# A change to a kernel

A Trainium2 kernel in Tile for eight cores. Each change is traced through the code before it is run; then its result is given, and at the end why.

## The inputs

From the reference program:

~~~python
kernel_name = 'mk_xattn_ffn_d1_seqx_r8_feebc7'
~~~

The reference program's inputs, by name, type and shape, before any split over the cores:

~~~text
x: bfloat16 [64, 128, 128]
ctx_768: bfloat16 [64, 77, 96]
L0_xattn_w_q: bfloat16 [128, 1024]
L0_xattn_w_kv: bfloat16 [96, 2048]
L0_xattn_w_out: bfloat16 [1024, 128]
L0_xattn_b_out: bfloat16 [128]
L0_ffn_router_w: bfloat16 [8, 128]
L0_ffn_w1: bfloat16 [8, 176, 128]
L0_ffn_w2: bfloat16 [8, 128, 176]
L0_ffn_w3: bfloat16 [8, 176, 128]
L0_ffn_sw1: bfloat16 [176, 128]
L0_ffn_sw2: bfloat16 [128, 176]
L0_ffn_sw3: bfloat16 [176, 128]
~~~

## The kernel

This version passes the check below.

~~~python
from contextlib import ExitStack
import concourse.bass as bass
from concourse import mybir
from concourse.masks import make_identity
AF = mybir.ActivationFunctionType
ALU = mybir.AluOpType
F32 = mybir.dt.float32
BF16 = mybir.dt.bfloat16
F16 = mybir.dt.float16
NB = 8
NPAIR = 4
P = 128
NK = 77
NH = 16
EPS = 1e-5
def input_shard_spec():
    ax = ("core_a", "core_b", "hbm")
    return {"x": (ax, None, None), "ctx_768": (ax, None, None)}
def kernel(tc, ins, outs):
    nc = tc.nc
    x, ctx = ins["x"], ins["ctx_768"]
    out = outs[0]
    wq, wkv, wout, bout = (ins["L0_xattn_" + n] for n in ("w_q", "w_kv", "w_out", "b_out"))
    rw, w1, w2, w3, sw1, sw2, sw3 = (
        ins["L0_ffn_" + n] for n in ("router_w", "w1", "w2", "w3", "sw1", "sw2", "sw3")
    )
    ET = mybir.EngineType
    with ExitStack() as st:
        cst = st.enter_context(tc.tile_pool(name="cst", bufs=1))
        wk = st.enter_context(tc.tile_pool(name="wk", bufs=2))
        ps = st.enter_context(tc.tile_pool(name="ps", bufs=6, space=bass.MemoryType.PSUM))
        st.enter_context(tc.manual_schedule(engines={ET.PE, ET.Activation, ET.DVE, ET.Pool, ET.SP}))
        def bank(dt=F32):
            return ps.tile([P, 512 if dt == F32 else 1024], dt, name="bank", tag="bank")
        x_sb = cst.tile([P, NPAIR, 2, P], BF16, name="x_sb")
        xv = x[:, :, :].rearrange("(a h) (q j) f -> a (h q) j f", h=2, j=2)
        nc.sync.dma_start(out=x_sb[:, 0, :, :], in_=xv[0])
        ctx_sb = cst.tile([P, 5, 96], BF16, name="ctx_sb")
        cflat = ctx[:, :, :].rearrange("b k f -> (b k) f")
        nc.scalar.dma_start(out=ctx_sb[:, 0:4, :], in_=cflat[0:512, :].rearrange("(t p) f -> p t f", p=P))
        wkv_sb = cst.tile([96, 2048], BF16, name="wkv_sb")
        nc.scalar.dma_start(out=wkv_sb[:], in_=wkv[:, :])
        nc.sync.dma_start(out=ctx_sb[0:104, 4, :], in_=cflat[512:616, :])
        wq_sb = cst.tile([P, 1024], BF16, name="wq_sb")
        nc.sync.dma_start(out=wq_sb[:], in_=wq[:, :])
        nc.sync.dma_start(out=x_sb[:, 1:4, :, :], in_=xv[1:4].rearrange("a p j f -> p a j f"))
        b_sb = cst.tile([P, P], BF16, name="b_sb")
        nc.sync.dma_start(out=b_sb[:], in_=bout[:].unsqueeze(0).broadcast_to([P, P]))
        wout_sb = cst.tile([P, 8, P], BF16, name="wout_sb")
        nc.sync.dma_start(out=wout_sb[:], in_=wout[:, :].rearrange("(c p) f -> p c f", p=P))
        rw_sb = cst.tile([8, P], BF16, name="rw_sb")
        nc.sync.dma_start(out=rw_sb[:], in_=rw[:, :])
        identb = cst.tile([P, P], BF16, name="identb")
        make_identity(nc, identb[:])
        mhalf = cst.tile([P, 2], F32, name="mhalf")
        nc.gpsimd.memset(mhalf[:], -0.5)
        V = cst.tile([NK, NB, NH, 65], BF16, name="V")
        nc.gpsimd.memset(V[:, :, :, 64:65], 1.0)
        identh = cst.tile([P, P], F16, name="identh")
        nc.vector.tensor_copy(identh[:], identb[:])
        def ln_stats(src, nm):
            stt = wk.tile([P, 2, 6], F32, name="st" + nm)
            mv = wk.tile([P, 2, 2], F32, name="mv" + nm)
            for j in range(2):
                nc.vector.bn_stats(stt[:, j, :], src[:, j, :])
            for j in range(2):
                nc.vector.bn_aggr(mv[:, j, :], stt[:, j, :])
            rs = wk.tile([P, 2], F32, name="rs" + nm)
            nc.gpsimd.tensor_scalar(rs[:], mv[:, :, 1], EPS, None, op0=ALU.add)
            nc.gpsimd.tensor_tensor(rs[:], rs[:], mhalf[:], op=ALU.pow)
            return mv, rs
        def ln_apply(src, dst, mr, eng):
            mv, rs = mr
            for j in range(2):
                eng.tensor_scalar(
                    dst[:, j, :], src[:, j, :], mv[:, j, 0:1], rs[:, j:j + 1], op0=ALU.subtract, op1=ALU.mult
                )
        xb = cst.tile([P, NPAIR, 2, P], F32, name="xb")
        QT = cst.tile([P, 8, NPAIR, 2, P], BF16, name="QT")
        KT = cst.tile([P, 8, 616], BF16, name="KT")
        ctxT = cst.tile([96, 640], BF16, name="ctxT")
        xns, xnTs, lns = {}, {}, {}
        def ctx_transpose():
            pt = bank(BF16)
            for t in range(5):
                n = P if t < 4 else 104
                nc.tensor.transpose(pt[0:96, t * P:t * P + n], ctx_sb[0:n, t, :], identb[0:n, 0:n])
            nc.vector.tensor_copy(ctxT[:, 0:616], pt[0:96, 0:616])
        def p_stats(a):
            lns[a] = ln_stats(x_sb[:, a, :, :], "1")
        def p_apply(a):
            xns[a] = wk.tile([P, 2, P], F16, name="xn")
            ln_apply(x_sb[:, a, :, :], xns[a], lns[a], nc.vector)
        def p_xb(a):
            nc.gpsimd.tensor_tensor(
                xb[:, a, :, :], x_sb[:, a, :, :], b_sb[:].unsqueeze(1).broadcast_to([P, 2, P]), op=ALU.add
            )
        def p_xT(a):
            pt = bank(F16)
            for j in range(2):
                nc.tensor.transpose(pt[:, j * P:(j + 1) * P], xns[a][:, j, :], identh[:])
            xnTs[a] = wk.tile([P, 2 * P], F16, name="xnT")
            nc.vector.tensor_copy(xnTs[a][:], pt[:, 0:2 * P])
        def p_k(a, c0, n, ev):
            pk = bank()
            for i in range(n):
                c = c0 + i
                nc.tensor.matmul(
                    pk[:, i * 154:(i + 1) * 154], lhsT=wkv_sb[:, c * P:(c + 1) * P],
                    rhs=ctxT[:, a * 154:(a + 1) * 154], start=True, stop=True,
                )
            ev(KT[:, c0:c0 + n, a * 154:(a + 1) * 154], pk[:, 0:n * 154].rearrange("p (c n) -> p c n", c=n))
        def p_q(a, c0, ev):
            pq = bank()
            for i in range(2):
                c = c0 + i
                nc.tensor.matmul(
                    pq[:, i * 256:(i + 1) * 256], lhsT=wq_sb[:, c * P:(c + 1) * P], rhs=xnTs[a][:], start=True, stop=True
                )
            ev(QT[:, c0:c0 + 2, a, :, :].rearrange("p c j n -> p c (j n)"), pq[:].rearrange("p (c n) -> p c n", c=2))
        def p_v(b, g, ev):
            pv = bank()
            nc.tensor.matmul(
                pv[0:NK, :], lhsT=ctxT[:, b * NK:(b + 1) * NK],
                rhs=wkv_sb[:, 1024 + g * 512:1024 + (g + 1) * 512], start=True, stop=True,
            )
            ev(V[:, b, g * 8:(g + 1) * 8, 0:64], pv[0:NK, :].rearrange("p (h d) -> p h d", h=8))
        act, dve = nc.scalar.copy, nc.vector.tensor_copy
        def kv_units(a):
            u = [lambda c0=c0, n=n, e=e: p_k(a, c0, n, e) for c0, n, e in ((0, 3, dve), (3, 3, dve), (6, 2, act))]
            u += [lambda b=b, g=g: p_v(b, g, act) for b in (2 * a, 2 * a + 1) for g in range(2)]
            return u
        def q_units(a):
            return [lambda c0=c0: p_q(a, c0, act) for c0 in range(0, 8, 2)]
        wn, wT = {}, {}
        for nm in ("1", "3"):
            wn[nm] = cst.tile([P, 13, P], BF16, name="wn" + nm)
            wT[nm] = cst.tile([P, 13, P], BF16, name="wT" + nm)
        w2n = cst.tile([P, 9, 176], BF16, name="w2n")
        w2T = cst.tile([P, 13, P], BF16, name="w2T")
        rwT = cst.tile([P, 8], BF16, name="rwT")
        def load_moe_weights():
            for nm, w, s in (("1", w1, sw1), ("3", w3, sw3)):
                nc.gpsimd.dma_start(
                    out=wn[nm][:, 0:11, :],
                    in_=w[:, :, :].rearrange("e i h -> (e i) h").rearrange("(p t) h -> p t h", t=11),
                )
                nc.gpsimd.dma_start(out=wn[nm][0:88, 11:13, :], in_=s[:, :].rearrange("(p t) h -> p t h", t=2))
            nc.gpsimd.dma_start(out=w2n[:, 0:8, :], in_=w2[:, :, :].rearrange("e f i -> f e i"))
            nc.gpsimd.dma_start(out=w2n[:, 8, :], in_=sw2[:, :])
        def w13_unit(nm, lo, hi):
            t = wT[nm]
            pt = bank(BF16)
            for k in range(lo, hi):
                n = P if k < 11 else 88
                nc.tensor.transpose(pt[:, (k - lo) * P:(k - lo) * P + n], wn[nm][0:n, k, :], identb[0:n, 0:n])
            pv = pt[:].rearrange("p (k n) -> p k n", n=P)
            if hi <= 11:
                dve(t[:, lo:hi, :], pv[:, 0:hi - lo, :])
            else:
                dve(t[:, lo:11, :], pv[:, 0:11 - lo, :])
                dve(t[:, 11:13, 0:88], pv[:, 11 - lo:13 - lo, 0:88])
        def w2_unit(lo, hi):
            w2f = w2n[:, 0:8, :].rearrange("f e i -> f (e i)")
            pt = bank(BF16)
            for k in range(lo, hi):
                o = pt[:, (k - lo) * P:(k - lo + 1) * P]
                if k < 11:
                    nc.tensor.transpose(o, w2f[:, k::11], identb[:])
                else:
                    nc.tensor.transpose(o[0:88, :], w2n[:, 8, k - 11::2], identb[:])
            pv = pt[:].rearrange("p (k n) -> p k n", n=P)
            if hi <= 11:
                dve(w2T[:, lo:hi, :], pv[:, 0:hi - lo, :])
            else:
                dve(w2T[:, lo:11, :], pv[:, 0:11 - lo, :])
                dve(w2T[0:88, 11:13, :], pv[0:88, 11 - lo:13 - lo, :])
        def rw_unit():
            pt = bank(BF16)
            nc.tensor.transpose(pt[:, 0:8], rw_sb[:], identb[0:8, 0:8])
            dve(rwT[:], pt[:, 0:8])
        w_units = [
            lambda nm=nm, lo=lo, hi=hi: w13_unit(nm, lo, hi) for nm in ("1", "3") for lo, hi in ((0, 8), (8, 13))
        ] + [lambda lo=lo, hi=hi: w2_unit(lo, hi) for lo, hi in ((0, 8), (8, 13))]
        x1 = cst.tile([P, NPAIR, 2, P], F32, name="x1")
        xn2T = cst.tile([P, NPAIR, 2, P], F16, name="xn2T")
        grep = cst.tile([P, NPAIR, 2, 8, 16], BF16, name="grep")
        PTs, ons, onTs, x2s = {}, {}, {}, {}
        def s_unit(b):
            a, half = b // 2, b % 2
            cols = slice(half * 64, half * 64 + 64)
            PT = PTs[b] = wk.tile([NK, 2, 2, 4, P], BF16, name="PT")
            sps = []
            for g in range(2):
                sp = [bank(), bank()]
                sps.append(sp)
                for jj in range(4):
                    for par in range(2):
                        c = g * 4 + jj
                        r = par * 64
                        nc.tensor.matmul(
                            sp[par][0:NK, jj * P:(jj + 1) * P].rearrange("p (j n) -> p j n", j=2),
                            lhsT=KT[r:r + 64, c, b * NK:(b + 1) * NK], rhs=QT[r:r + 64, c, a, :, cols],
                            start=True, stop=True,
                        )
            for g in range(2):
                for par in range(2):
                    nc.scalar.activation(
                        PT[:, g, par, :, :], sps[g][par][0:NK, :].rearrange("p (h n) -> p h n", h=4), AF.Exp, scale=0.125
                    )
        def o_unit(b, g):
            if g == 0:
                ons[b] = wk.tile([P, NH, 64], F16, name="on")
            PT, on = PTs[b], ons[b]
            po = pp.tile([P, 2, 512], F32, name="po", tag="po")
            for par in range(2):
                for jj in range(4):
                    nc.tensor.matmul(
                        po[:, par, jj * 65:(jj + 1) * 65], lhsT=PT[:, g, par, jj, :],
                        rhs=V[:, b, g * 8 + 2 * jj + par, :], start=True, stop=True,
                    )
            pov = po[:, :, 0:260].rearrange("p k (j n) -> p k j n", n=65)
            rc = wk.tile([P, 2, 4], F32, name="rc")
            nc.vector.reciprocal(rc[:], pov[:, :, :, 64])
            nc.vector.tensor_tensor(
                on[:, g * 8:(g + 1) * 8, :].rearrange("p (j k) n -> p k j n", k=2), pov[:, :, :, 0:64],
                rc[:].unsqueeze(3).broadcast_to([P, 2, 4, 64]), op=ALU.mult,
            )
        def t_unit(b):
            a, half = b // 2, b % 2
            if half == 0:
                onTs[a] = wk.tile([P, 8, 2, P], F16, name="onT")
            pt = bank(F16)
            for c in range(8):
                nc.tensor.transpose(
                    pt[:, c * P:(c + 1) * P], ons[b][:, 2 * c:2 * c + 2, :].rearrange("p h d -> p (h d)"), identh[:]
                )
            nc.vector.tensor_copy(
                onTs[a][:, :, :, half * 64:half * 64 + 64], pt[:].rearrange("p (c j n) -> p c j n", c=8, j=2)
            )
        def f1_unit(a):
            onT = onTs[a]
            pa = bank()
            for j in range(2):
                for c in range(8):
                    nc.tensor.matmul(
                        pa[:, j * P:(j + 1) * P], lhsT=onT[:, c, j, :], rhs=wout_sb[:, c, :], start=(c == 0), stop=(c == 7)
                    )
            nc.vector.tensor_tensor(
                x1[:, a, :, :], pa[:, 0:2 * P].rearrange("p (j f) -> p j f", j=2), xb[:, a, :, :], op=ALU.add
            )
            mr = ln_stats(x1[:, a, :, :], "2")
            x2s[a] = wk.tile([P, 2, P], F16, name="xn2")
            ln_apply(x1[:, a, :, :], x2s[a], mr, nc.gpsimd)
        def f2_unit(a):
            pt = bank(F16)
            for j in range(2):
                nc.tensor.transpose(pt[:, j * P:(j + 1) * P], x2s[a][:, j, :], identh[:])
            nc.vector.tensor_copy(xn2T[:, a, :, :], pt[:, 0:2 * P].rearrange("p (j n) -> p j n", j=2))
        def f3_unit(a):
            pl = bank()
            for j in range(2):
                nc.tensor.matmul(pl[:, j * 8:(j + 1) * 8], lhsT=xn2T[:, a, j, :], rhs=rwT[:], start=True, stop=True)
            lg = wk.tile([P, 2, 8], F32, name="lg")
            nc.vector.tensor_copy(lg[:], pl[:, 0:16].rearrange("p (j e) -> p j e", j=2))
            m8 = wk.tile([P, 2, 8], F32, name="m8")
            gt = wk.tile([P, 2, 8], F32, name="gt")
            for j in range(2):
                nc.vector.max(m8[:, j, :], lg[:, j, :])
            for j in range(2):
                nc.vector.scalar_tensor_tensor(
                    gt[:, j, :], lg[:, j, :], m8[:, j, 1:2], lg[:, j, :], op0=ALU.is_ge, op1=ALU.mult
                )
            nc.gpsimd.tensor_copy(
                grep[:, a, :, :, :].rearrange("p j e r -> p (j e) r"),
                gt[:].rearrange("p j e -> p (j e)").unsqueeze(2).broadcast_to([P, 16, 16]),
            )
        yo = cst.tile([P, NPAIR, 2, P], BF16, name="yo")
        G = cst.tile([P, 2, 512], BF16, name="G")
        hTs, pys, p3s, ss, sgs = {}, {}, {}, {}, {}
        def g_unit(q):
            pg = bank()
            for i in range(4):
                nc.tensor.matmul(
                    pg[:, i * P:(i + 1) * P], lhsT=grep[:, 2 * q + i // 2, i % 2, :, :].rearrange("p e r -> p (e r)"),
                    rhs=identb[:], start=True, stop=True,
                )
            nc.vector.tensor_copy(G[:, q, :], pg[:])
        def rows(k):
            return P if k < 11 else 88
        def h1_unit(q, k):
            n = rows(k)
            p1 = bank()
            rhs = xn2T[:, 2 * q:2 * q + 2, :, :].rearrange("p a j n -> p (a j n)")
            nc.tensor.matmul(p1[0:n, :], lhsT=wT["1"][:, k, 0:n], rhs=rhs, start=True, stop=True)
            s = ss[q, k] = wk.tile([P, 512], BF16, name="s", bufs=4)
            nc.scalar.activation(s[0:n, :], p1[0:n, :], AF.Silu)
        def h3_unit(q, k):
            n = rows(k)
            p3 = p3s[q, k] = bank()
            rhs = xn2T[:, 2 * q:2 * q + 2, :, :].rearrange("p a j n -> p (a j n)")
            nc.tensor.matmul(p3[0:n, :], lhsT=wT["3"][:, k, 0:n], rhs=rhs, start=True, stop=True)
        def gate_unit(q, k):
            if k >= 11:
                sgs[q, k] = ss[q, k]
                return
            sg = sgs[q, k] = wk.tile([P, 512], BF16, name="sg", bufs=4)
            (nc.gpsimd if k % 2 == 0 else nc.vector).tensor_tensor(sg[:], ss[q, k][:], G[:, q, :], op=ALU.mult)
        def mult_unit(q, k):
            n = rows(k)
            if k == 0:
                hTs[q] = wk.tile([P, 13, 512], BF16, name="hT")
            nc.vector.tensor_tensor(hTs[q][0:n, k, :], p3s[q, k][0:n, :], sgs[q, k][0:n, :], op=ALU.mult)
        def y_unit(q, k):
            n = rows(k)
            if k == 0:
                pys[q] = py.tile([P, 512], F32, name="py", tag="py")
            for i in range(4):
                nc.tensor.matmul(
                    pys[q][:, i * P:(i + 1) * P], lhsT=hTs[q][0:n, k, i * P:(i + 1) * P], rhs=w2T[0:n, k, :],
                    start=(k == 0 and i == 0), stop=(k == 12 and i == 3), skip_group_check=True,
                )
        def out_unit(q):
            nc.vector.tensor_tensor(
                yo[:, 2 * q:2 * q + 2, :, :].rearrange("p a j f -> p (a j f)"), pys[q][:],
                x1[:, 2 * q:2 * q + 2, :, :].rearrange("p a j f -> p (a j f)"), op=ALU.add,
            )
        def run(units):
            for u in units:
                u()
        with tc.tile_pool(name="pp", bufs=1, space=bass.MemoryType.PSUM) as pp:
            p_stats(0)
            ctx_transpose()
            p_apply(0)
            p_stats(1)
            kv = kv_units(0)
            run(kv[0:3])
            p_xT(0)
            p_apply(1)
            run(q_units(0))
            run(kv[3:])
            for a in range(NPAIR):
                p_xb(a)
            load_moe_weights()
            p_xT(1)
            fillers = {}
            for a in range(1, NPAIR):
                u = kv_units(a) + q_units(a)
                fillers[2 * a - 2] = u[0:5]
                fillers[2 * a - 1] = u[5:]
            fillers[6] = w_units[0:3]
            fillers[7] = w_units[3:]
            def slot(b):
                f = list(fillers.get(b, []))
                def fill(n=1):
                    for _ in range(n):
                        if f:
                            f.pop(0)()
                s_unit(b)
                if b >= 1:
                    o_unit(b - 1, 0)
                fill(2)
                if b >= 1:
                    o_unit(b - 1, 1)
                if b == 0:
                    rw_unit()
                if b >= 5 and b % 2 == 1:
                    f3_unit((b - 5) // 2)
                fill(2)
                if b >= 2:
                    t_unit(b - 2)
                if b % 2 == 0 and b + 2 < NB and b // 2 + 2 < NPAIR:
                    p_stats(b // 2 + 2)
                fill(1)
                if b >= 4 and b % 2 == 0:
                    f2_unit((b - 4) // 2)
                if b >= 3 and b % 2 == 1:
                    f1_unit((b - 3) // 2)
                    if (b + 1) // 2 + 1 < NPAIR:
                        a = (b + 1) // 2 + 1
                        p_apply(a)
                        p_xT(a)
                elif b == 1:
                    p_apply(2)
                    p_xT(2)
                fill(9)
            for b in range(NB):
                slot(b)
            o_unit(7, 0)
            t_unit(6)
            o_unit(7, 1)
            f2_unit(2)
            f3_unit(1)
        py = st.enter_context(tc.tile_pool(name="py", bufs=2, space=bass.MemoryType.PSUM))
        g_unit(0)
        side = {
            1: [lambda: t_unit(7), lambda: f3_unit(2)], 3: [lambda: f1_unit(3)], 8: [lambda: f2_unit(3)],
            10: [lambda: f3_unit(3)], 12: [lambda: g_unit(1)],
        }
        steps = [(q, k) for q in range(2) for k in range(13)]
        for i in range(len(steps) + 4):
            if i < 26:
                h1_unit(*steps[i])
            if 2 <= i < 28:
                h3_unit(*steps[i - 2])
            if 1 <= i < 27:
                gate_unit(*steps[i - 1])
            if 2 <= i < 28:
                mult_unit(*steps[i - 2])
            if i >= 4:
                y_unit(*steps[i - 4])
                if steps[i - 4][1] == 12:
                    out_unit(steps[i - 4][0])
            run(side.get(i, []))
        every = [cst.tile([P, 8, 2, P], BF16, name=f"every{a}") for a in range(NPAIR)]
        with tc.collective(replica_groups=[list(range(8))], shared_outs=[e[:] for e in every], sems=NPAIR) as cc:
            for a in range(NPAIR):
                inc = cc.remote_dma_broadcast_einops(
                    every[a][:], yo[:, a, :, :], remote_sem=cc.sems[a], repeat="R p j f -> S p R j f"
                )
                cc.wait_inc(cc.sems[a], inc, acquire=[every[a][:]])
        ov = out[:, :, :].rearrange("(r a h) (q j) f -> a r (h q) (j f)", r=8, h=2, j=2)
        for a in range(NPAIR):
            for r0 in range(0, 8, 4):
                nc.sync.dma_start(
                    out=ov[a, r0:r0 + 4].rearrange("r p n -> p r n"),
                    in_=every[a][:, r0:r0 + 4, :, :].rearrange("p r j f -> p r (j f)"),
                )
~~~

## The check

Each version is built for the chip and then run in the instruction-level simulator with its race detector on. The run must end, and the outputs must be finite and agree with the reference within bounds. A version can fail by a data race, a semaphore race, a deadlock, NaN or inf, wrong values, a read of memory that it has not written, or a refusal by the build. The simulator fills memory that was never written with NaN and refuses most reads of bytes that still belong to an earlier tile. Tile gives a tile its slot at its first write; tiles of one tag take their slots in the order in which the code first writes them, while other ready work may be reordered; a deadlock over slots is found when the kernel is built.

## Change 1, to the kernel above

~~~diff
--- before.py
+++ after.py
@@ -28,10 +28,12 @@
     with ExitStack() as st:
         cst = st.enter_context(tc.tile_pool(name="cst", bufs=1))
         wk = st.enter_context(tc.tile_pool(name="wk", bufs=2))
-        ps = st.enter_context(tc.tile_pool(name="ps", bufs=6, space=bass.MemoryType.PSUM))
+        ps = st.enter_context(tc.tile_pool(name="ps", bufs=4, space=bass.MemoryType.PSUM))
+        px = st.enter_context(tc.tile_pool(name="px", bufs=2, space=bass.MemoryType.PSUM))
+        pp = st.enter_context(tc.tile_pool(name="pp", bufs=1, space=bass.MemoryType.PSUM))
         st.enter_context(tc.manual_schedule(engines={ET.PE, ET.Activation, ET.DVE, ET.Pool, ET.SP}))
-        def bank(dt=F32):
-            return ps.tile([P, 512 if dt == F32 else 1024], dt, name="bank", tag="bank")
+        def bank(dt=F32, pool=px):
+            return pool.tile([P, 512 if dt == F32 else 1024], dt, name="bank", tag="bank")
         x_sb = cst.tile([P, NPAIR, 2, P], BF16, name="x_sb")
         xv = x[:, :, :].rearrange("(a h) (q j) f -> a (h q) j f", h=2, j=2)
         nc.sync.dma_start(out=x_sb[:, 0, :, :], in_=xv[0])
@@ -90,16 +92,21 @@
             lns[a] = ln_stats(x_sb[:, a, :, :], "1")
         def p_apply(a):
             xns[a] = wk.tile([P, 2, P], F16, name="xn")
-            ln_apply(x_sb[:, a, :, :], xns[a], lns[a], nc.vector)
+            ln_apply(x_sb[:, a, :, :], xns[a], lns[a], nc.vector if a == 0 else nc.gpsimd)
         def p_xb(a):
             nc.gpsimd.tensor_tensor(
                 xb[:, a, :, :], x_sb[:, a, :, :], b_sb[:].unsqueeze(1).broadcast_to([P, 2, P]), op=ALU.add
             )
         def p_xT(a):
+            xnTs[a] = wk.tile([P, 2 * P], F16, name="xnT")
+            if a:
+                nc.sync.dma_start_transpose(
+                    out=xnTs[a][:].rearrange("p (j n) -> p j n", j=2), in_=xns[a][:].rearrange("p j f -> p (j f)")
+                )
+                return
             pt = bank(F16)
             for j in range(2):
                 nc.tensor.transpose(pt[:, j * P:(j + 1) * P], xns[a][:, j, :], identh[:])
-            xnTs[a] = wk.tile([P, 2 * P], F16, name="xnT")
             nc.vector.tensor_copy(xnTs[a][:], pt[:, 0:2 * P])
         def p_k(a, c0, n, ev):
             pk = bank()
@@ -128,7 +135,7 @@
         act, dve = nc.scalar.copy, nc.vector.tensor_copy
         def kv_units(a):
             u = [lambda c0=c0, n=n, e=e: p_k(a, c0, n, e) for c0, n, e in ((0, 3, dve), (3, 3, dve), (6, 2, act))]
-            u += [lambda b=b, g=g: p_v(b, g, act) for b in (2 * a, 2 * a + 1) for g in range(2)]
+            u += [lambda b=b, g=g: p_v(b, g, dve if g else act) for b in (2 * a, 2 * a + 1) for g in range(2)]
             return u
         def q_units(a):
             return [lambda c0=c0: p_q(a, c0, act) for c0 in range(0, 8, 2)]
@@ -137,51 +144,36 @@
             wn[nm] = cst.tile([P, 13, P], BF16, name="wn" + nm)
             wT[nm] = cst.tile([P, 13, P], BF16, name="wT" + nm)
         w2n = cst.tile([P, 9, 176], BF16, name="w2n")
+        w2p = cst.tile([P, 13, P], BF16, name="w2p")
+        nc.gpsimd.memset(w2p[:, 12, 48:128], 0.0)
         w2T = cst.tile([P, 13, P], BF16, name="w2T")
         rwT = cst.tile([P, 8], BF16, name="rwT")
         def load_moe_weights():
             for nm, w, s in (("1", w1, sw1), ("3", w3, sw3)):
-                nc.gpsimd.dma_start(
+                nc.sync.dma_start(
                     out=wn[nm][:, 0:11, :],
                     in_=w[:, :, :].rearrange("e i h -> (e i) h").rearrange("(p t) h -> p t h", t=11),
                 )
-                nc.gpsimd.dma_start(out=wn[nm][0:88, 11:13, :], in_=s[:, :].rearrange("(p t) h -> p t h", t=2))
-            nc.gpsimd.dma_start(out=w2n[:, 0:8, :], in_=w2[:, :, :].rearrange("e f i -> f e i"))
-            nc.gpsimd.dma_start(out=w2n[:, 8, :], in_=sw2[:, :])
-        def w13_unit(nm, lo, hi):
-            t = wT[nm]
-            pt = bank(BF16)
-            for k in range(lo, hi):
-                n = P if k < 11 else 88
-                nc.tensor.transpose(pt[:, (k - lo) * P:(k - lo) * P + n], wn[nm][0:n, k, :], identb[0:n, 0:n])
-            pv = pt[:].rearrange("p (k n) -> p k n", n=P)
-            if hi <= 11:
-                dve(t[:, lo:hi, :], pv[:, 0:hi - lo, :])
-            else:
-                dve(t[:, lo:11, :], pv[:, 0:11 - lo, :])
-                dve(t[:, 11:13, 0:88], pv[:, 11 - lo:13 - lo, 0:88])
-        def w2_unit(lo, hi):
-            w2f = w2n[:, 0:8, :].rearrange("f e i -> f (e i)")
-            pt = bank(BF16)
-            for k in range(lo, hi):
-                o = pt[:, (k - lo) * P:(k - lo + 1) * P]
-                if k < 11:
-                    nc.tensor.transpose(o, w2f[:, k::11], identb[:])
-                else:
-                    nc.tensor.transpose(o[0:88, :], w2n[:, 8, k - 11::2], identb[:])
-            pv = pt[:].rearrange("p (k n) -> p k n", n=P)
-            if hi <= 11:
-                dve(w2T[:, lo:hi, :], pv[:, 0:hi - lo, :])
-            else:
-                dve(w2T[:, lo:11, :], pv[:, 0:11 - lo, :])
-                dve(w2T[0:88, 11:13, :], pv[0:88, 11 - lo:13 - lo, :])
+                nc.sync.dma_start(out=wn[nm][:, 11, :], in_=s[0:128, :])
+                nc.sync.dma_start(out=wn[nm][0:48, 12, :], in_=s[128:176, :])
+            nc.sync.dma_start(out=w2n[:, 0:8, :], in_=w2[:, :, :].rearrange("e f i -> f e i"))
+            nc.sync.dma_start(out=w2n[:, 8, :], in_=sw2[:, :])
+        def w13_unit(nm):
+            nc.sync.dma_start_transpose(
+                out=wT[nm][:, 0:12, :], in_=wn[nm][:, 0:12, :].rearrange("p t h -> p (t h)")
+            )
+            nc.sync.dma_start_transpose(out=wT[nm][:, 12, 0:48], in_=wn[nm][0:48, 12, :])
+        def w2p_unit():
+            w2f = w2n[:, 0:8, :].rearrange("f e i -> f (e i)").rearrange("f (m t) -> f t m", t=11)
+            nc.gpsimd.tensor_copy(w2p[:, 0:11, :], w2f)
+            nc.gpsimd.tensor_copy(w2p[:, 11:13, :].rearrange("f t m -> f (t m)")[:, 0:176], w2n[:, 8, :])
+        def w2_unit():
+            nc.sync.dma_start_transpose(out=w2T[:, 0:12, :], in_=w2p[:, 0:12, :].rearrange("f t m -> f (t m)"))
+            nc.sync.dma_start_transpose(out=w2T[:, 12, :], in_=w2p[:, 12, :])
         def rw_unit():
             pt = bank(BF16)
             nc.tensor.transpose(pt[:, 0:8], rw_sb[:], identb[0:8, 0:8])
             dve(rwT[:], pt[:, 0:8])
-        w_units = [
-            lambda nm=nm, lo=lo, hi=hi: w13_unit(nm, lo, hi) for nm in ("1", "3") for lo, hi in ((0, 8), (8, 13))
-        ] + [lambda lo=lo, hi=hi: w2_unit(lo, hi) for lo, hi in ((0, 8), (8, 13))]
         x1 = cst.tile([P, NPAIR, 2, P], F32, name="x1")
         xn2T = cst.tile([P, NPAIR, 2, P], F16, name="xn2T")
         grep = cst.tile([P, NPAIR, 2, 8, 16], BF16, name="grep")
@@ -192,7 +184,7 @@
             PT = PTs[b] = wk.tile([NK, 2, 2, 4, P], BF16, name="PT")
             sps = []
             for g in range(2):
-                sp = [bank(), bank()]
+                sp = [bank(F32, ps), bank(F32, ps)]
                 sps.append(sp)
                 for jj in range(4):
                     for par in range(2):
@@ -229,14 +221,9 @@
         def t_unit(b):
             a, half = b // 2, b % 2
             if half == 0:
-                onTs[a] = wk.tile([P, 8, 2, P], F16, name="onT")
-            pt = bank(F16)
-            for c in range(8):
-                nc.tensor.transpose(
-                    pt[:, c * P:(c + 1) * P], ons[b][:, 2 * c:2 * c + 2, :].rearrange("p h d -> p (h d)"), identh[:]
-                )
-            nc.vector.tensor_copy(
-                onTs[a][:, :, :, half * 64:half * 64 + 64], pt[:].rearrange("p (c j n) -> p c j n", c=8, j=2)
+                onTs[a] = wk.tile([P, 8, 2, 2, 64], F16, name="onT")
+            nc.sync.dma_start_transpose(
+                out=onTs[a][:, :, half, :, :].rearrange("p c j n -> p c (j n)"), in_=ons[b][:].rearrange("p h d -> p (h d)")
             )
         def f1_unit(a):
             onT = onTs[a]
@@ -244,7 +231,7 @@
             for j in range(2):
                 for c in range(8):
                     nc.tensor.matmul(
-                        pa[:, j * P:(j + 1) * P], lhsT=onT[:, c, j, :], rhs=wout_sb[:, c, :], start=(c == 0), stop=(c == 7)
+                        pa[:, j * P:(j + 1) * P], lhsT=onT[:, c, :, j, :], rhs=wout_sb[:, c, :], start=(c == 0), stop=(c == 7)
                     )
             nc.vector.tensor_tensor(
                 x1[:, a, :, :], pa[:, 0:2 * P].rearrange("p (j f) -> p j f", j=2), xb[:, a, :, :], op=ALU.add
@@ -253,10 +240,7 @@
             x2s[a] = wk.tile([P, 2, P], F16, name="xn2")
             ln_apply(x1[:, a, :, :], x2s[a], mr, nc.gpsimd)
         def f2_unit(a):
-            pt = bank(F16)
-            for j in range(2):
-                nc.tensor.transpose(pt[:, j * P:(j + 1) * P], x2s[a][:, j, :], identh[:])
-            nc.vector.tensor_copy(xn2T[:, a, :, :], pt[:, 0:2 * P].rearrange("p (j n) -> p j n", j=2))
+            nc.sync.dma_start_transpose(out=xn2T[:, a, :, :], in_=x2s[a][:].rearrange("p j f -> p (j f)"))
         def f3_unit(a):
             pl = bank()
             for j in range(2):
@@ -287,25 +271,33 @@
                 )
             nc.vector.tensor_copy(G[:, q, :], pg[:])
         def rows(k):
-            return P if k < 11 else 88
+            return P if k < 12 else 48
+        turn = [0]
+        def mbank():
+            turn[0] += 1
+            return bank(F32, px if turn[0] % 3 == 0 else ps)
         def h1_unit(q, k):
             n = rows(k)
-            p1 = bank()
+            p1 = mbank()
             rhs = xn2T[:, 2 * q:2 * q + 2, :, :].rearrange("p a j n -> p (a j n)")
             nc.tensor.matmul(p1[0:n, :], lhsT=wT["1"][:, k, 0:n], rhs=rhs, start=True, stop=True)
             s = ss[q, k] = wk.tile([P, 512], BF16, name="s", bufs=4)
             nc.scalar.activation(s[0:n, :], p1[0:n, :], AF.Silu)
         def h3_unit(q, k):
             n = rows(k)
-            p3 = p3s[q, k] = bank()
+            p3 = mbank()
             rhs = xn2T[:, 2 * q:2 * q + 2, :, :].rearrange("p a j n -> p (a j n)")
             nc.tensor.matmul(p3[0:n, :], lhsT=wT["3"][:, k, 0:n], rhs=rhs, start=True, stop=True)
+            p3s[q, k] = p3
+            if k % 3 == 1:
+                p3s[q, k] = wk.tile([P, 512], BF16, name="h3s", bufs=3)
+                nc.scalar.copy(p3s[q, k][0:n, :], p3[0:n, :])
         def gate_unit(q, k):
             if k >= 11:
                 sgs[q, k] = ss[q, k]
                 return
             sg = sgs[q, k] = wk.tile([P, 512], BF16, name="sg", bufs=4)
-            (nc.gpsimd if k % 2 == 0 else nc.vector).tensor_tensor(sg[:], ss[q, k][:], G[:, q, :], op=ALU.mult)
+            (nc.vector if k in (4, 8) else nc.gpsimd).tensor_tensor(sg[:], ss[q, k][:], G[:, q, :], op=ALU.mult)
         def mult_unit(q, k):
             n = rows(k)
             if k == 0:
@@ -313,116 +305,125 @@
             nc.vector.tensor_tensor(hTs[q][0:n, k, :], p3s[q, k][0:n, :], sgs[q, k][0:n, :], op=ALU.mult)
         def y_unit(q, k):
             n = rows(k)
-            if k == 0:
-                pys[q] = py.tile([P, 512], F32, name="py", tag="py")
+            if (q, k) == (0, 0):
+                po = pp.tile([P, 2, 512], F32, name="po", tag="po")
+                pys[0], pys[1] = po[:, 0, :], po[:, 1, :]
             for i in range(4):
                 nc.tensor.matmul(
                     pys[q][:, i * P:(i + 1) * P], lhsT=hTs[q][0:n, k, i * P:(i + 1) * P], rhs=w2T[0:n, k, :],
                     start=(k == 0 and i == 0), stop=(k == 12 and i == 3), skip_group_check=True,
                 )
-        def out_unit(q):
+        def out_unit(a):
             nc.vector.tensor_tensor(
-                yo[:, 2 * q:2 * q + 2, :, :].rearrange("p a j f -> p (a j f)"), pys[q][:],
-                x1[:, 2 * q:2 * q + 2, :, :].rearrange("p a j f -> p (a j f)"), op=ALU.add,
+                yo[:, a, :, :].rearrange("p j f -> p (j f)"), pys[a // 2][:, (a % 2) * 256:(a % 2) * 256 + 256],
+                x1[:, a, :, :].rearrange("p j f -> p (j f)"), op=ALU.add,
             )
         def run(units):
             for u in units:
                 u()
-        with tc.tile_pool(name="pp", bufs=1, space=bass.MemoryType.PSUM) as pp:
-            p_stats(0)
-            ctx_transpose()
-            p_apply(0)
-            p_stats(1)
-            kv = kv_units(0)
-            run(kv[0:3])
-            p_xT(0)
-            p_apply(1)
-            run(q_units(0))
-            run(kv[3:])
-            for a in range(NPAIR):
-                p_xb(a)
-            load_moe_weights()
-            p_xT(1)
-            fillers = {}
-            for a in range(1, NPAIR):
-                u = kv_units(a) + q_units(a)
-                fillers[2 * a - 2] = u[0:5]
-                fillers[2 * a - 1] = u[5:]
-            fillers[6] = w_units[0:3]
-            fillers[7] = w_units[3:]
-            def slot(b):
-                f = list(fillers.get(b, []))
-                def fill(n=1):
-                    for _ in range(n):
-                        if f:
-                            f.pop(0)()
-                s_unit(b)
-                if b >= 1:
-                    o_unit(b - 1, 0)
-                fill(2)
-                if b >= 1:
-                    o_unit(b - 1, 1)
-                if b == 0:
-                    rw_unit()
-                if b >= 5 and b % 2 == 1:
-                    f3_unit((b - 5) // 2)
-                fill(2)
-                if b >= 2:
-                    t_unit(b - 2)
-                if b % 2 == 0 and b + 2 < NB and b // 2 + 2 < NPAIR:
-                    p_stats(b // 2 + 2)
-                fill(1)
-                if b >= 4 and b % 2 == 0:
-                    f2_unit((b - 4) // 2)
-                if b >= 3 and b % 2 == 1:
-                    f1_unit((b - 3) // 2)
-                    if (b + 1) // 2 + 1 < NPAIR:
-                        a = (b + 1) // 2 + 1
-                        p_apply(a)
-                        p_xT(a)
-                elif b == 1:
-                    p_apply(2)
-                    p_xT(2)
-                fill(9)
-            for b in range(NB):
-                slot(b)
-            o_unit(7, 0)
-            t_unit(6)
-            o_unit(7, 1)
-            f2_unit(2)
-            f3_unit(1)
-        py = st.enter_context(tc.tile_pool(name="py", bufs=2, space=bass.MemoryType.PSUM))
+        every = [cst.tile([P, 8, 2, P], BF16, name=f"every{a}") for a in range(NPAIR)]
+        ov = out[:, :, :].rearrange("(r a h) (q j) f -> a r (h q) (j f)", r=8, h=2, j=2)
+        def send(cc, a):
+            inc = cc.remote_dma_broadcast_einops(
+                every[a][:], yo[:, a, :, :], remote_sem=cc.sems[a], repeat="R p j f -> S p R j f"
+            )
+            cc.wait_inc(cc.sems[a], inc, acquire=[every[a][:]])
+        def store(a):
+            for r0, eng in ((0, nc.sync), (4, nc.sync)):
+                eng.dma_start(
+                    out=ov[a, r0:r0 + 4].rearrange("r p n -> p r n"),
+                    in_=every[a][:, r0:r0 + 4, :, :].rearrange("p r j f -> p r (j f)"),
+                )
+        p_stats(0)
+        ctx_transpose()
+        p_apply(0)
+        p_stats(1)
+        kv = kv_units(0)
+        run(kv[0:3])
+        p_xT(0)
+        p_apply(1)
+        p_xT(1)
+        run(q_units(0))
+        run(kv[3:])
+        load_moe_weights()
+        for a in range(NPAIR):
+            p_xb(a)
+        w2p_unit()
+        fillers = {}
+        for a in range(1, NPAIR):
+            u = kv_units(a) + q_units(a)
+            fillers[2 * a - 2] = u[0:5]
+            fillers[2 * a - 1] = u[5:]
+        def slot(b):
+            f = list(fillers.get(b, []))
+            def fill(n=1):
+                for _ in range(n):
+                    if f:
+                        f.pop(0)()
+            s_unit(b)
+            if b >= 1:
+                o_unit(b - 1, 0)
+            fill(2)
+            if b >= 1:
+                o_unit(b - 1, 1)
+                t_unit(b - 1)
+            if b == 0:
+                rw_unit()
+            if b == 1:
+                w13_unit("1")
+            if b == 2:
+                w13_unit("3")
+            if b == 4:
+                w2_unit()
+            if b >= 5 and b % 2 == 1:
+                f3_unit((b - 5) // 2)
+            fill(2)
+            if b % 2 == 0 and b + 2 < NB and b // 2 + 2 < NPAIR:
+                p_stats(b // 2 + 2)
+                p_apply(b // 2 + 2)
+                p_xT(b // 2 + 2)
+            fill(1)
+            if b >= 3 and b % 2 == 1:
+                f1_unit((b - 3) // 2)
+                f2_unit((b - 3) // 2)
+            fill(9)
+        for b in range(NB):
+            slot(b)
+        o_unit(7, 0)
         g_unit(0)
+        o_unit(7, 1)
+        t_unit(7)
         side = {
-            1: [lambda: t_unit(7), lambda: f3_unit(2)], 3: [lambda: f1_unit(3)], 8: [lambda: f2_unit(3)],
-            10: [lambda: f3_unit(3)], 12: [lambda: g_unit(1)],
+            1: [lambda: f3_unit(2)], 4: [lambda: f1_unit(3), lambda: f2_unit(3)],
+            9: [lambda: f3_unit(3)], 12: [lambda: g_unit(1)],
         }
         steps = [(q, k) for q in range(2) for k in range(13)]
-        for i in range(len(steps) + 4):
-            if i < 26:
-                h1_unit(*steps[i])
-            if 2 <= i < 28:
-                h3_unit(*steps[i - 2])
-            if 1 <= i < 27:
-                gate_unit(*steps[i - 1])
-            if 2 <= i < 28:
-                mult_unit(*steps[i - 2])
-            if i >= 4:
-                y_unit(*steps[i - 4])
-                if steps[i - 4][1] == 12:
-                    out_unit(steps[i - 4][0])
-            run(side.get(i, []))
-        every = [cst.tile([P, 8, 2, P], BF16, name=f"every{a}") for a in range(NPAIR)]
+        def moe(i0, i1):
+            for i in range(i0, i1):
+                if i < 26:
+                    h1_unit(*steps[i])
+                if 2 <= i < 28:
+                    h3_unit(*steps[i - 2])
+                if 1 <= i < 27:
+                    gate_unit(*steps[i - 1])
+                if 2 <= i < 28:
+                    mult_unit(*steps[i - 2])
+                if i >= 4:
+                    y_unit(*steps[i - 4])
+                    if steps[i - 4][1] == 12:
+                        q = steps[i - 4][0]
+                        out_unit(2 * q)
+                        out_unit(2 * q + 1)
+                run(side.get(i, []))
+        moe(0, 18)
         with tc.collective(replica_groups=[list(range(8))], shared_outs=[e[:] for e in every], sems=NPAIR) as cc:
-            for a in range(NPAIR):
-                inc = cc.remote_dma_broadcast_einops(
-                    every[a][:], yo[:, a, :, :], remote_sem=cc.sems[a], repeat="R p j f -> S p R j f"
-                )
-                cc.wait_inc(cc.sems[a], inc, acquire=[every[a][:]])
-        ov = out[:, :, :].rearrange("(r a h) (q j) f -> a r (h q) (j f)", r=8, h=2, j=2)
-        for a in range(NPAIR):
-            for r0 in range(0, 8, 4):
-                nc.sync.dma_start(
-                    out=ov[a, r0:r0 + 4].rearrange("r p n -> p r n"),
-                    in_=every[a][:, r0:r0 + 4, :, :].rearrange("p r j f -> p r (j f)"),
-                )
+            send(cc, 0)
+            store(0)
+            moe(18, 21)
+            send(cc, 1)
+            store(1)
+            moe(21, 30)
+            send(cc, 2)
+            store(2)
+            send(cc, 3)
+            store(3)
~~~

### Trace

1. The hunks in order.
   - Pools: `ps` falls to 4, `px` of 2 is added, and `pp` is hoisted (1 slot, two banks). `bank()` now defaults to `px`.
   - `p_apply`: Pool for a>0. `p_xT`: DMA transpose on SP for a>0.
   - `kv_units`: odd-g V copies go to DVE.
   - MoE weights: loads move to SP, the shared rows split 128+48, `w2p` is added, and DMA transposes replace PE ones.
   - `s_unit` takes `ps` banks.
   - `t_unit`/`f1_unit`: `onT` becomes [P,8,2,2,64] and is filled by DMA. `f2_unit`: DMA transpose.
   - MoE: `rows`, `mbank`, `h3s`, a new gate split, `pys` as halves of a `po` tile, and a per-pair `out_unit`.
   - Main order: `t_unit(b-1)`, `f2` right after `f1`, and the MoE loop cut into three parts inside the collective.

2. PSUM space. 4 + 2 + 2 = 8 banks, which is all the Trainium skill gives per partition. The old `py` pool of 2 is removed, so nothing further is requested. This fits exactly.

3. Are `px` slots reused before their readers are emitted?
   - `p_k`, `p_q`, `p_v`, `rw_unit`, `f1_unit`, `f3_unit` and `g_unit` each write one bank and emit its evacuation inside the same unit.
   - `s_unit` takes four `ps` banks, emits 16 matmuls, then four Exp reads. The next `s_unit` comes after them.
   - No slot waits on a later instruction.

4. MoE banks, by `turn`.
   - i=0: h1(0) turn 1, `ps`. i=1: h1(1) turn 2, `ps`.
   - i=2: h1(2) turn 3, `px`; h3(0) turn 4, `ps`. i=3: h1(3) turn 5, `ps`; h3(1) turn 6, `px`.
   - Middle, i=13: h1(1,0) and h3(0,11), each closed by Silu and by `mult_unit` in the same iteration. i=27: h3(1,12) only.
   - An h3 bank with k%3==1 is released by `nc.scalar.copy`. The others are released by `mult_unit`, whose `sgs` was emitted one iteration earlier.
   - The side units hold `px` only within themselves. Program order is a valid serial order, so in-order queues cannot form a cycle here.

5. The `wk` tags.
   - `s`, 4 slots: step i is last read by gate at i+1, or for k>=11 by mult at i+2, and reuse is at i+4. `sg`: written at i+1, read at i+2. `h3s`: written and read in one iteration.
   - `xnT`, 2 slots: `p_xT(2)` in slot 0 needs xnT(0), whose `q_units(0)` ran before the slots. `p_xT(3)` in slot 2 needs xnT(1), whose last reader is in `fillers[1]`. Both are emitted earlier.
   - `onT`: the tile for a=2 starts with `t_unit(4)` in slot 5; `f1_unit(0)` ran in slot 3.
   - `PT`: s_unit(b+2) follows o_unit(b,1) from slot b+1.
   - `po`, one slot: each `o_unit` reads it out before the next. `y_unit(0,0)` at i=4 comes after `o_unit(7,1)`. Nothing takes `po` afterwards.

6. Values of the `onT` path.
   - `QT[r:r + 64, c, a, :, cols]` orders queries as (j, 64), so partition m of `on` is j*64+n.
   - The transpose gives out[p, c, m] = on[m, c*128+p], stored at [:, c, half, j, n].
   - `lhsT=onT[:, c, :, j, :]` reads (half, n) at fixed j, which is the half*64+n row order of `xb`. It is a two-free-dimension stationary operand, step 128 over 2 and step 1 over 64, giving 128 columns.
   - The Trainium skill describes an operand as a start address with step/count pairs, so the form is encodable. No printed line shows the builder accepting a three-dimensional `lhsT`, so a small risk stays.

7. Values of the weight path.
   - Row p*11+t sits in wn[p, t]; the transpose gives wT[h, t, p].
   - `w2p[f, t, m]` = w2f[f, m*11+t], so w2T[m, t, f] has the same hidden index m*11+t. Partition m belongs to expert m//16, matching `grep`'s e*16+r.
   - Shared hidden rows 0..127 are k=11 and 128..175 are k=12, on both sides. `rows(12)` = 48 matches `wT[nm][:, 12, 0:48]`. The gate skips k>=11, as it should for shared rows.

8. Is anything unwritten read?
   - wn[:, 11] gets 128 rows and wn[0:48, 12] gets 48; the transposes read exactly these.
   - The flat copy into `w2p[:, 11:13]` covers 176 of 256, ending at [12, 48]. `nc.gpsimd.memset(w2p[:, 12, 48:128], 0.0)` writes the other 80, so the full [128,128] transpose of block 12 reads only written bytes.
   - `h3s` and `s` are touched only in rows 0:n, and `hTs` likewise. This closes.

9. DMA transpose rules from the Trainium skill: HWDGE only, 2-byte dtype, SBUF destination, partitions a multiple of 16, 32-byte alignment.
   - All are on `nc.sync`; dtypes are BF16 or F16; partitions are 128 or 48.
   - Block offsets are multiples of 256 bytes, also for the `half` offset (128 elements).
   - Two transposing streams would corrupt each other, but only SP issues them, so there is one stream.

10. Transposes against remote writes. The skill warns of a hang when they overlap. The last transpose is `f2_unit(3)` at i=4, and `send(cc, 0)` comes after i=17 and depends on `yo`. A core's own send is therefore far behind its own transposes. A peer's write may reach a slower core, but `tc.collective` carries the readiness handshake, and Tile serialises transposes against remote sends. Those lines are not printed.

11. Accumulation in shared `po`. `pys[0]` and `pys[1]` are 512 fp32 each, one bank each. `start` on (k==0, i==0) clears only its own bank, and i=1..3 then overwrite on clear bits. While DVE runs `out_unit(0)` on bank 0, PE writes bank 1, so there is no collision. The y steps of q=0 end at i=16, and out_unit(0) and (1) follow there.

12. Sends. `yo[:, 0]` and `yo[:, 1]` are written at i=16, before sends 0 and 1. `yo[:, 2]` and `[:, 3]` are written at i=29, before sends 2 and 3. Each core sends `a` before waiting on `cc.sems[a]`, with one semaphore per pair, so no core's send depends on a peer's later send. `store(a)` follows `wait_inc` with `acquire=[every[a][:]]`. Whichever queue holds the wait, the remaining MoE work is delayed only until the peers send.

13. SP and Pool order. SP: p_xT(1) waits on Pool `p_apply(1)`, then the weight loads run. Pool: `p_xb`, then `w2p_unit` waiting on `w2n`, then `p_apply(2)`. Pool's wait needs SP's load, and SP's earlier wait needs only earlier Pool work. There is no cycle.
    - Pool's new operands (`p_apply`, `w2p`, gates) are all in SBUF, never PSUM.

14. Order of producers near the MoE.
    - f3(0) and f3(1) in slots 5 and 7 follow f2(0) and f2(1) in slots 3 and 5. g_unit(0) follows both.
    - f3(3) at i=9 follows f2(3) at i=4; g_unit(1) at i=12 precedes gate(1,0) at i=14. h1(1,0) at i=13 has all of xn2T[:, 2:4].

15. Weighing. No certain fault was found. The riskiest new access is the transposed `onT` read through the 3-D `lhsT`: its order is closed by `onTs[a][:, :, half, :, :]`, and its acceptance by the builder is only probable. Next comes MoE work inside the collective. The forecast is a pass, with a build refusal or a hang in the collective as the remaining risks.

Verdict before the run: it passes the check (chance of passing: 75 in 100).

### Result

The version was refused by the build.

~~~text
AssertionError: matmul: the stationary operand (lhsT) lowers to [[2048, 128], [128, 2], [1, 64]], which must be a [K, M] pattern with exactly one free dimension (got 3 dims including the partition dim); slice or rearrange lhsT so its free dims merge (the compiler back end: "RHS AP can only have one free dimension")
~~~

## Trying a fix

Step 6 already found this fault. The refused `lhsT=onT[:, c, :, j, :]` is the message's [[2048, 128], [128, 2], [1, 64]]: the half step of 128 exceeds the 64-element run, so no merge. One matmul per half, into its own 64 rows of `pa`, leaves one free dimension.

~~~diff
--- before.py
+++ after.py
@@ -230,8 +230,10 @@
             pa = bank()
             for j in range(2):
-                for c in range(8):
-                    nc.tensor.matmul(
-                        pa[:, j * P:(j + 1) * P], lhsT=onT[:, c, :, j, :], rhs=wout_sb[:, c, :], start=(c == 0), stop=(c == 7)
-                    )
+                for h in range(2):
+                    for c in range(8):
+                        nc.tensor.matmul(
+                            pa[h * 64:h * 64 + 64, j * P:(j + 1) * P], lhsT=onT[:, c, h, j, :],
+                            rhs=wout_sb[:, c, :], start=(c == 0), stop=(c == 7),
+                        )
             nc.vector.tensor_tensor(
                 x1[:, a, :, :], pa[:, 0:2 * P].rearrange("p (j f) -> p j f", j=2), xb[:, a, :, :], op=ALU.add
~~~

The stationary operand is now [[2048, 128], [1, 64]], and rows h*64+n still match `xb`. Each group of eight closes before the next starts, and `start` clears only bits of its own two quadrants or of finished groups. New is an output that starts at partition 64, a legal column tile. The refusal came before the simulator ran, so the DMA transposes and the MoE work inside the collective remain untested; a pass is still likelier than not. Chance of passing: 72 in 100.

The patched version passed the check.

The pass confirms that one matmul per half for each `j` and `c`, with a stationary operand of one free dimension, is accepted and gives right values; the patched version was not run on a chip. The patch cures the fault for the check and keeps the DMA transposes. It gives up the full-width operand: `f1_unit` issues 32 matmuls of 64 columns instead of 16 of 128. The try's "already found" overstates step 6, which called it a "small risk".

## Why change 1 failed

The rule comes from the build's message: a stationary operand is one partition dimension and one free dimension. Before the change `lhsT=onT[:, c, j, :]` was one run of 128. The PE transposes were evacuated by a `tensor_copy` that placed each half at `half * 64:half * 64 + 64`, so both halves of one j lay side by side.

On a chip. The build refuses this version, so no program exists and nothing reaches a chip.

The trace in hindsight. Step 6 reached the line and let it through: "so the form is encodable", from the Trainium skill's statement that an operand is a start address with step/count pairs. That statement describes operands in general; the build allows a stationary operand less, one free dimension. Step 6 left acceptance as a "small risk", and step 15 ranked it first among the risks, yet called it "probable" under a forecast of a pass.

The printed code held a sign. In `g_unit` the stationary operand is flattened with `rearrange("p e r -> p (e r)")`, and the other `lhsT` operands are slices with one free dimension. In `s_unit`, by contrast, the moving `QT[r:r + 64, c, a, :, cols]` keeps two.

Step 12 is also loose: "Whichever queue holds the wait" assumes a queue does. By default `cc.wait_inc` itself executes nothing; later accesses to the `acquire` buffers wait. The later MoE units touch no `every` tile, so the wait does not delay them as the step says; that nothing hangs there is unaffected, and the patched version ran to its end. Step 1 misplaces the MoE parts: only `moe(18, 21)` and `moe(21, 30)` are inside the collective, and `moe(0, 18)` stands before it.

To carry over. When a change alters the layout of a tile used as `lhsT`, write out the slice's step and count pairs and check that the free dimensions merge into one; a moving operand with two free dimensions in the same kernel is no evidence for the stationary one.
